# A change to a kernel

A Trainium2 kernel in raw Bass. Each change is traced through the code before it is run; then its result is given, and at the end why.

## The inputs

From the reference program:

~~~python
kernel_name = 'mk_conv_preact_d1_conv_nchw384_r2_6287c4'
_drawn_inputs = setup_inputs
def setup_inputs(seed: int=0):
    np.random.seed(seed)
    _w = jnp.asarray
    def _rec_inputs():
        import jax
        import jax.numpy as jnp
        _gk = jax.random.key(seed)
        x = -0.0001538 + 1 * jax.random.normal(jax.random.fold_in(_gk, 1), (16, 192, 32, 32), jnp.float32)
        return x
    x = _rec_inputs()
    def _L0_conv_setup():
        import jax, jax.numpy as jnp
        import numpy as np
        DIM = 192
        DIM_HEAD = 32
        NUM_HEAD = DIM // DIM_HEAD
        SCALE = DIM_HEAD ** (-0.5)
        key = jax.random.key(seed)
        k1, k2, k3, k4 = jax.random.split(key, 4)
        x = jax.random.normal(k1, (16, DIM, 32, 32), dtype=jnp.float32)
        qkv_w = jax.random.normal(k2, (3 * DIM, DIM), dtype=jnp.float32) * DIM ** (-0.5)
        proj_w = jax.random.normal(k3, (DIM, DIM), dtype=jnp.float32) * DIM ** (-0.5)
        proj_b = jax.random.normal(k4, (DIM,), dtype=jnp.float32) * 0.01
        return {'x': x, 'qkv_w': qkv_w, 'proj_w': proj_w, 'proj_b': proj_b}
    _L0_conv_all = _L0_conv_setup()
    _L0_conv_in = {k: v for k, v in _L0_conv_all.items() if k in ('qkv_w', 'proj_w', 'proj_b')}
    del _L0_conv_all
    return {'x': x, 'L0_conv_qkv_w': _L0_conv_in['qkv_w'], 'L0_conv_proj_w': _L0_conv_in['proj_w'], 'L0_conv_proj_b': _L0_conv_in['proj_b']}
def setup_inputs(seed=0):
    import zlib
    import numpy as np
    out = dict(_drawn_inputs(seed))
    spreads = {}
    factors = {'L0_conv_proj_b': 6.007}
    for name, (base, spread) in spreads.items():
        noise = np.random.default_rng([zlib.crc32(name.encode()), seed]).standard_normal(out[name].shape)
        drawn = base * np.exp(spread * noise) if base else spread * noise
        out[name] = jnp.asarray(drawn.astype(out[name].dtype))
    for name, factor in factors.items():
        out[name] = (out[name] * factor).astype(out[name].dtype)
    return out
~~~

## The kernel

This version passes the check below. Parts that the changes do not touch are left out, as marked.

~~~python
from contextlib import ExitStack
from math import sqrt
import numpy as np
import concourse.bass as bass
from concourse import mybir
F32 = mybir.dt.float32
F16 = mybir.dt.float16
ALU = mybir.AluOpType
ACT = mybir.ActivationFunctionType
AX_X = mybir.AxisListType.X
BATCH = 16
C = 192
H = W = 32
N = H * W
HEADS = 6
D = C // HEADS
GROUPS = 32
GROUP = C // GROUPS
EPS = 1e-5
SCALE = D ** -0.5
P = 128
HALF = 512
HALVES = N // HALF
TILES = N // P
PAIRS = HEADS // 2
SLOTS = PAIRS * TILES
CB = C - P
SCORE_UNITS = 4
SCORE_BANKS = 3
MAX_BANKS = 3
MAX_UNITS = SCORE_UNITS * SLOTS // MAX_BANKS
RING = 4
PAIR_RING = 4
STACK = 3 * D
SHIFTED = STACK + 2
SHIFT = 2.0 ** 15
LIMIT = 8192.0
XHAT_MAX = sqrt(GROUP * N)
PROJ_LIMIT = 64.0
LEAD = 12
SHIFT_SLOTS = {5: 1, 13: 2, 21: 0}
STATS_AT = ((8, 1), (9, 1), (10, 1), (11, 1))
STATS_OUT_SLOT, STATS_IN_SLOT = 18, 20
AGGREGATE_AT = (22, 2)
RSTD_SLOT = 23
NORM_OUT_SLOT, NORM_IN_SLOT = 0, 1
XHAT_AT = ((3, 3), (4, 1), (5, 3), (6, 1), (6, 3), (7, 3), (9, 1), (9, 3))
XLO_SLOTS = (8, 10)
QK_FIRST_SLOTS = (12, 13, 14, 15, 16, 17)
QK_SECOND_SLOTS = (19, 21, 22)
V_SECOND_SLOTS = (10, 13, 14, 15)
SHIFT_FIRST_SLOTS = {20: 0}
SHIFT_LAST_SLOTS = {4: 1, 12: 2}
XHAT_SECOND_AT = ((16, 1), (16, 3), (17, 1), (17, 3), (18, 1), (18, 3), (19, 1), (19, 3))
XLO_SECOND_SLOTS = (18, 20)
RSTD_SECOND_SLOT = 11
STACK_FIRST_SLOTS = {16: 0, 18: 1, 20: 2}
NORM_SECOND_SLOTS = (17, 19)
LOAD_SECOND_SLOT = 23
V_SLOTS = (7, 8, 9, 11)
QK_SLOTS = (12, 15, 19)
QK_LATE_SLOTS = (3, 4, 6)
PROJ_SLOTS = (17, 20, 22)
SUMS_SLOTS = {10: 0, 18: 1, 2: 2}
EXTRA_SLOTS = (*SHIFT_SLOTS, *V_SLOTS, *QK_SLOTS, *QK_LATE_SLOTS, *PROJ_SLOTS, *SUMS_SLOTS)
assert len(set(EXTRA_SLOTS)) == len(EXTRA_SLOTS)
STACK_SLOTS = {7: 0, 9: 1, 11: 2}
QK_READERS = ((0, 1), (0, 2), (1, 2))
LOAD_SLOT = 10
PAIR = 2
PAIRS_A_HEAD = TILES // PAIR
BIAS_AT = ((10, 1), (11, 3))
QUAD_AT = 1
ADDED = (2, 4, 8, 10)
READY = (2, 6, 8, 10)
HEADS_TAKEN = TILES
SUMS_SPREAD = TILES + 4
INVERTED = TILES + 5
INV_SPREAD = TILES + 6
INV_GATHERED = TILES + 7
DIVIDED = TILES + 10
MOVED = (23, 22, 22)
VALUES_UNIT, HEADS_UNIT = 2, 3
SHIFT_UNIT = 3
STATS = 4
GROUP_STEPS = 3
XHAT = 8
LO = 2
MOVE = 16
ATTN_MOVES = 4
LAST = PAIRS * BATCH - 1
BLOCKS = 3
Y_MOVES = 3
STACK_MOVES = 6
# ... lines 95 to 97 left out
        self.parity = at % 2
# ... lines 99 to 102 left out
        self.first, self.second = at == -2, at == -1
# ... lines 104 to 127 left out
    def maxed(self, s):
        if s < SLOTS - LEAD:
            return (self.b, self.parity, s + LEAD) if self.attend else None
        return (self.b + 1, 1 - self.parity, s + LEAD - SLOTS) if self.follow else None
# ... lines 132 to 135 left out
    def made(self, i):
        return (self.b + 2, self.parity) if i < len(self.qk_slots) else (self.b + 1, 1 - self.parity)
    def ordinal(self, slot):
        return self.extras + sum(self.extra(s) is not None for s in range(slot))
    def due(self, s, offset, every):
        at = s - offset
        if at % every == 0 and at >= 0 and self.attend:
            return [(self.b, self.parity, at // every)]
        if at % every == 0 and -SLOTS <= at < 0 and self.tail and not (self.closing and at == -every):
            return [(self.b - 1, 1 - self.parity, (at + SLOTS) // every)]
        return []
    def moved(self, s):
        return [x for p in range(PAIRS) for x in self.due(s, MOVED[p], TILES) if x[2] == p]
SPREAD = 4 * HALF // P
SETUP = 19
def run_steps(step):
    extras = 0
    for at in range(-3, BATCH + 1):
        st = Step(at, at, extras)
        step(st)
        extras = st.ordinal(SLOTS)
    return extras
def due(count):
    return count > 0
def group_norm_attention(nc, x, qkv_wT, proj_wT, proj_b, identity, out):
    with ExitStack() as ctx:
        def sb(name, shape, dt):
            return ctx.enter_context(nc.sbuf_tensor(name, shape, dt))
        def psum(name, shape):
            return ctx.enter_context(nc.psum_tensor(name, shape, F32))
        def sem(name):
            return ctx.enter_context(nc.semaphore(name))
        scores_ps = psum("scores_ps", [P, SCORE_BANKS, HALF])
        max_ps = psum("max_ps", [P, MAX_BANKS, HALF])
        extra_ps = psum("extra_ps", [P, HALF])
        heads_ps = psum("heads_ps", [P, HALF])
        q_stack = sb("q_stack", [P, 2, HEADS, N], F16)
        k_stack = sb("k_stack", [P, 2, HEADS, N], F16)
        v_sb = sb("v_sb", [P, 2, TILES, C], F32)
        probs = sb("probs", [P, 2, RING, N], F32)
        prob_pairs = sb("prob_pairs", [P, 2, PAIR_RING, N], F32)
# ... lines 177 to 181 left out
        qk_hi = sb("qk_hi", [P, 3, N], F16)
        qk_lo = sb("qk_lo", [P, 3, N], F16)
# ... lines 184 to 187 left out
        inv_rows = nc.dram_tensor("inv_rows", (4, HALF), F32, kind="Internal").ap()
# ... lines 189 to 193 left out
        attn_a_lo = sb("attn_a_lo", [P, N], F16)
        attn_b = sb("attn_b", [P, N], F16)
        x_res = sb("x_res", [P, BLOCKS, HALF], F32)
        w_f32 = prob_pairs[:, 0, 0:2, 0:3 * C]
        wp_f32 = prob_pairs[:, 0, 2:4, 0:C]
        w_abs = prob_pairs[:, 1, 0:2, 0:3 * C]
        wp_abs = prob_pairs[:, 1, 2:4, 0:C]
        w_hi = sb("w_hi", [P, 2, 3 * C], F16)
        w_lo = sb("w_lo", [P, 2, 3 * C], F16)
        wp_hi = sb("wp_hi", [P, 2, C], F16)
        wp_lo = sb("wp_lo", [P, 2, C], F16)
        bias = sb("bias", [P, 2], F32)
        ident = sb("ident", [P, P], F32)
        ones = sb("ones", [P, P], F32)
        l1_max = sb("l1_max", [P, 4], F32)
        unscale = sb("unscale", [P, 4], F32)
        rescale = sb("rescale", [P, 4], F32)
        proj_unscale = sb("proj_unscale", [P, 1], F32)
        exp_scale = sb("exp_scale", [P, 1], F32)
        half_stats = sb("half_stats", [P, 2, HALVES, 6], F32)
        stats_rows = nc.dram_tensor("stats_rows", (C, 6 * HALVES), F32, kind="Internal").ap()
        group_stats = sb("group_stats", [GROUPS, GROUP * 6 * HALVES], F32)
        group_mv = sb("group_mv", [GROUPS, 2], F32)
        var_eps = sb("var_eps", [GROUPS, 1], F32)
        neg_mu = sb("neg_mu", [GROUPS, 1], F32)
        minus_half = sb("minus_half", [GROUPS, 1], F32)
        group_norm = sb("group_norm", [GROUPS, 2], F32)
        norm_rows = nc.dram_tensor("norm_rows", (C, 2), F32, kind="Internal").ap()
        chan_norm = sb("chan_norm", [P, 2, 2, 2], F32)
        half_max = sb("half_max", [P, 2, TILES, HALVES], F32)
        neg_max = sb("neg_max", [P, 2 * TILES], F32)
        shift_rows = sb("shift_rows", [2 * TILES, 2, P], F16)
        const_loaded = sem("const_loaded")
        setup = sem("setup")
        l1_ready = sem("l1_ready")
        shift_set = sem("shift_set")
        x_loaded = [sem(f"x_loaded{i}") for i in range(2)]
        stats_step = sem("stats_step")
        stats_out = sem("stats_out")
        stats_in = sem("stats_in")
        stats_seen = sem("stats_seen")
        group_step = sem("group_step")
        rstd_step = sem("rstd_step")
        norm_out = sem("norm_out")
        norm_in = sem("norm_in")
# ... lines 239 to 267 left out
        def qk_bank(st, i):
            if not st.first or i == 0:
                return extra_ps[:, :]
            return heads_ps[:, :] if i == 1 else (scores_ps[:, i - 2, :] if i < 5 else max_ps[:, 0, :])
# ... lines 272 to 278 left out
        def _(sp):
            def load_x(j):
                sp.dma_start(x_sb[:, j % 2, 0, :], x[j, 0:P, :]).then_inc(x_loaded[j % 2], MOVE)
                for r in range(2):
                    sp.dma_start(x_sb[CB * r:CB * (r + 1), j % 2, 1, :], x[j, P:C, :]).then_inc(x_loaded[j % 2], MOVE)
            load_x(0)
            sp.dma_start(w_f32[:, 0, :], qkv_wT[0:P, :]).then_inc(const_loaded, MOVE)
            for r in range(2):
                sp.dma_start(w_f32[CB * r:CB * (r + 1), 1, :], qkv_wT[P:C, :]).then_inc(const_loaded, MOVE)
            sp.dma_start(wp_f32[:, 0, :], proj_wT[0:P, :]).then_inc(const_loaded, MOVE)
            for r in range(2):
                sp.dma_start(wp_f32[CB * r:CB * (r + 1), 1, :], proj_wT[P:C, :]).then_inc(const_loaded, MOVE)
            sp.dma_start(bias[:, :], proj_b).then_inc(const_loaded, MOVE)
            sp.dma_start(ident[:, :], identity).then_inc(const_loaded, MOVE)
            load_x(1)
            def write_stats(j):
                sp.wait_ge(stats_step, STATS * (j + 1))
                if due(j):
                    sp.wait_ge(stats_in, MOVE * j)
                for t, rows in enumerate((P, CB)):
                    sp.dma_start(stats_rows[P * t:P * t + rows, :],
                                 half_stats[0:rows, t, :, :].rearrange("p a b -> p (a b)")
                                 ).then_inc(stats_out, MOVE)
            def read_stats(j):
                sp.wait_ge(stats_out, 2 * MOVE * (j + 1))
                if due(j):
                    sp.wait_ge(group_step, GROUP_STEPS * j)
                sp.dma_start(group_stats[:, :],
                             stats_rows[:, :].rearrange("(g c) k -> g (c k)", c=GROUP)
                             ).then_inc(stats_in, MOVE)
            def write_norm(j):
                sp.wait_ge(rstd_step, 2 * (j + 1))
                if due(j):
                    sp.wait_ge(norm_in, 3 * MOVE * j)
                sp.dma_start(norm_rows[:, :].rearrange("(g c) k -> g c k", c=GROUP),
                             group_norm[:, :].unsqueeze(1).broadcast_to([GROUPS, GROUP, 2])
                             ).then_inc(norm_out, MOVE)
            def read_norm(j):
                sp.wait_ge(norm_out, MOVE * (j + 1))
                if due(j - 1):
                    sp.wait_ge(xhat_ready, XHAT * (j - 1))
                sp.dma_start(chan_norm[:, j % 2, 0, :], norm_rows[0:P, :]).then_inc(norm_in, MOVE)
                for r in range(2):
                    sp.dma_start(chan_norm[CB * r:CB * (r + 1), j % 2, 1, :],
                                 norm_rows[P:C, :]).then_inc(norm_in, MOVE)
            write_stats(0)
            read_stats(0)
            write_norm(0)
            write_stats(1)
            read_norm(0)
            read_stats(1)
            def stack_pair(par, p):
                for stack, row, parts in ((q_stack, 2 * D * p, (qk_hi, qk_lo, qk_hi)),
                                          (k_stack, C + 2 * D * p, (qk_hi, qk_hi, qk_lo))):
                    for n, part in enumerate(parts):
                        sp.dma_start(stack[D * n:D * (n + 1), par, 2 * p:2 * p + 2, :],
                                     part[row % P:row % P + 2 * D, row // P, :]).then_inc(stacked[p], MOVE)
            def step(st):
                b = st.b
                for s in range(SLOTS):
# ... lines 339 to 345 left out
                        read_stats(b + 3)
                    if st.first and s in STACK_FIRST_SLOTS:
                        sp.wait_ge(extra_freed, st.ordinal(s))
                        stack_pair(st.parity, STACK_FIRST_SLOTS[s])
                    if st.first and s == NORM_SECOND_SLOTS[0]:
                        write_norm(1)
                    if st.first and s == NORM_SECOND_SLOTS[1]:
                        read_norm(1)
                    if s in STACK_SLOTS and st.late:
                        sp.wait_ge(extra_freed, st.ordinal(QK_LATE_SLOTS[-1]) + 1)
# ... lines 356 to 407 left out
            for half in range(HALVES):
                sp.dma_start(out[BATCH - 1, P:C, HALF * half:HALF * (half + 1)],
                             x_res[CB * half:CB * (half + 1), 2, :]).then_inc(y_stored, MOVE)
            sp.wait_ge(y_stored, MOVE * (Y_MOVES * (BATCH - 1) + 2 * HALVES))
        @block.tensor
        def _(pe):
            pe.wait_ge(setup, 5)
            for i in range(4):
                ps = extra_ps[:, 0:C] if i == 3 else (scores_ps[:, i, 0:C] if i < 2 else max_ps[:, 0, 0:C])
                w = (wp_abs[:, :, :] if i == 3 else w_abs[:, :, C * i:C * (i + 1)])
                pe.matmul(ps, ones[:, :], w[:, 0, :], start=True, stop=False)
                last = pe.matmul(ps, ones[0:CB, :], w[0:CB, 1, :], start=False, stop=True)
            last.then_inc(l1_ready, 1)
            def in_groups(to, weights, moving, start, stop):
                for at in range(0, weights.shape[-1], D):
                    last = pe.matmul(to[at:at + D, :], weights[:, at:at + D], moving, start=start, stop=stop)
                return last
# ... lines 425 to 444 left out
            def fill(st, s, part):
# ... lines 446 to 450 left out
                if kind == "shift" and part == 0:
                    pe.wait_ge(neg_max_ready, PAIRS * st.shifted(i)[0] + i + 1)
                    last = pe.transpose(extra_ps[0:2 * TILES, 0:P], neg_max[:, :], ident[:, :])
                elif kind == "qk":
                    t, half = divmod(i, 2)
                    j, par = st.made(i)
                    if i == 0 and part == 0:
                        pe.wait_ge(xlo_ready, LO * (j + 1))
                    o, n = slice(P * t, P * (t + 1)), slice(HALF * half, HALF * (half + 1))
                    last = product(part, qk_bank(st, i), w_hi[:, :, o], w_lo[:, :, o], xhat_a_hi[:, par, n],
                                   xhat_a_lo[:, par, n], xhat_b[:, par, n])
                elif kind == "v":
                    par, o = 1 - st.parity, slice(2 * C, 3 * C)
                    n = slice(P * (2 * i + part), P * (2 * i + part + 1))
                    to = extra_ps[:, C * part:C * (part + 1)]
                    in_groups(to, xhat_a_hi[:, par, n], w_hi[:, 0, o], True, False)
# ... lines 467 to 513 left out
            def weigh(b, par, s):
# ... lines 515 to 518 left out
                for half in range(HALVES):
                    for a in range(2):
                        at, h = D * (2 * half + a), 2 * p + a
                        last = pe.matmul(heads_ps[at:at + D, :],
                                         v_sb[:, par, tile, D * h:D * (h + 1)],
                                         probs[:, a, s % RING, HALF * half:HALF * (half + 1)],
                                         start=(tile == 0), stop=(tile == TILES - 1))
                last.then_inc(heads_done, 1)
            pe.wait_ge(setup, SETUP)
            pe.wait_ge(shift_set, 1)
            def step(st):
                for s in range(SLOTS):
                    for u in range(SCORE_UNITS):
                        if st.attend:
                            score(st, s, u)
                        if u == VALUES_UNIT:
                            if s == 0 and st.tail:
                                weigh(st.b - 1, 1 - st.parity, SLOTS - 1)
                            elif s > 0 and st.attend:
                                weigh(st.b, st.parity, s - 1)
                        if u == 2 and st.extra(s) is not None and st.extra(s)[0] == "shift":
                            fill(st, s, 0)
                        if st.maxed(s) is not None:
                            row_max(st, s, u)
                        if u >= 2 and st.extra(s) is not None and st.extra(s)[0] != "shift":
                            fill(st, s, u - 2)
# ... lines 545 to 571 left out
        def _(act):
# ... lines 573 to 598 left out
            def split_heads(st, s):
                for j, par, p in st.due(s, DIVIDED + 1, TILES):
                    k = PAIRS * j + p
                    act.wait_ge(divided, k + 1)
                    if due(k):
                        act.wait_ge(attn_moved, MOVE * ATTN_MOVES * k)
                    nc.scalar.copy(heads_hi[:, :], heads_out[:, :]).then_inc(heads_hi_ready, 1)
            def normalise(st, k):
                t, hi, half = k // 4, k // 2 % 2, k % 2
                if k == 0:
                    act.wait_ge(norm_in, 3 * MOVE * (st.b + 3))
                    if due(st.b + 2):
                        act.wait_ge(xlo_ready, LO * (st.b + 2))
                n = slice(HALF * half, HALF * (half + 1))
                to = (xhat[:, t, n], (xhat_a_hi, xhat_b)[t][:, st.parity, n])[hi]
# ... lines 614 to 631 left out
            def step(st):
                for s in range(SLOTS):
                    take(st, s)
                    if st.attend:
                        for u in range(SCORE_UNITS):
                            a, half = divmod(u, 2)
                            g = SCORE_UNITS * (SLOTS * st.b + s) + u
                            if u == 0 and due(SLOTS * st.b + s - RING + 1):
                                act.wait_ge(heads_done, SLOTS * st.b + s - RING + 1)
                                was, q = divmod((s - RING) // PAIR, PAIRS_A_HEAD)
                                act.wait_ge(pairs_added, ADDED[-1] * (PAIRS * st.b + was) + ADDED[q])
                            act.wait_ge(scores_ready, g + 1)
                            nc.scalar.activation(probs[:, a, s % RING, HALF * half:HALF * (half + 1)],
                                                 scores_ps[:, u_bank(s, u), :], ACT.Exp,
                                                 scale=exp_scale[:, 0:1]).then_inc(probs_ready, 1)
                            between(st, s, u)
                    else:
                        for u in range(SCORE_UNITS):
                            between(st, s, u)
# ... lines 651 to 655 left out
        def _(pool):
            nc.gpsimd.memset(k_stack[STACK:SHIFTED, :, :, :], SHIFT).then_inc(shift_set, 1)
            def scale_rows(j):
                pool.wait_ge(group_step, GROUP_STEPS * (j + 1))
                if due(j):
                    pool.wait_ge(norm_out, MOVE * j)
                nc.gpsimd.tensor_tensor(group_norm[:, 0:1], var_eps[:, :], minus_half[:, :],
                                        ALU.pow).then_inc(rstd_step, 1)
                pool.wait_ge(rstd_step, 2 * j + 1)
                nc.gpsimd.tensor_tensor(group_norm[:, 1:2], neg_mu[:, :], group_norm[:, 0:1],
                                        ALU.mult).then_inc(rstd_step, 1)
            def step(st):
                for s in range(SLOTS):
# ... lines 669 to 695 left out
                    if st.attend and s % PAIR == 1 and not (k == LAST and q > QUAD_AT):
# ... lines 697 to 703 left out
                        if q == QUAD_AT:
                            for a in range(2):
                                pool.wait_ge(pairs_added, ADDED[-1] * k + ADDED[q] + a - 1)
                                nc.gpsimd.tensor_tensor(prob_pairs[:, a, q, :], prob_pairs[:, a, q, :],
                                                        prob_pairs[:, a, q - 1, :],
                                                        ALU.add).then_inc(pairs_added, 1)
                    if st.first and s == RSTD_SECOND_SLOT:
                        scale_rows(1)
                    if st.take_stats and s == RSTD_SLOT:
                        scale_rows(st.b + 3)
            scale_rows(0)
            run_steps(step)
        @block.vector
        def _(dve):
            def half_statistics(j, n):
                t, half = divmod(n, 2)
                if n == 0:
                    dve.wait_ge(x_loaded[j % 2], MOVE * 3 * (j // 2 + 1))
                    if due(j):
                        dve.wait_ge(stats_out, 2 * MOVE * j)
                nc.vector.bn_stats(half_stats[:, t, half, :],
                                   x_sb[:, j % 2, t, HALF * half:HALF * (half + 1)]).then_inc(stats_step, 1)
            def statistics(j):
                dve.wait_ge(stats_in, MOVE * (j + 1))
                if due(j):
                    dve.wait_ge(rstd_step, 2 * j)
                dve.sem_inc(stats_seen, 1)
                nc.vector.bn_aggr(group_mv[:, :], group_stats[:, :]).then_inc(group_step, 1)
                dve.wait_ge(group_step, GROUP_STEPS * j + 1)
                nc.vector.tensor_scalar(var_eps[:, :], group_mv[:, 1:2], EPS, None,
                                        ALU.add).then_inc(group_step, 1)
                nc.vector.tensor_scalar(neg_mu[:, :], group_mv[:, 0:1], -1.0, None,
                                        ALU.mult).then_inc(group_step, 1)
            nc.vector.memset(minus_half[:, :], -0.5)
            nc.vector.memset(ones[:, :], 1.0).then_inc(setup, 1)
            for n in range(2 * HALVES):
                half_statistics(0, n)
            dve.wait_ge(const_loaded, MOVE * 8)
            for t in range(2):
                for w, absolute in ((w_f32, w_abs), (wp_f32, wp_abs)):
                    nc.vector.scalar_tensor_tensor(out=absolute[:, t, :], in0=w[:, t, :], scalar=-1.0,
                                                   in1=w[:, t, :], op0=ALU.mult,
                                                   op1=ALU.max).then_inc(setup, 1)
            statistics(0)
            for n in range(2 * HALVES):
                half_statistics(1, n)
            dve.wait_ge(l1_ready, 1)
            nc.vector.tensor_reduce(l1_max[:, 0:2], scores_ps[:, 0:2, 0:C], AX_X, ALU.max).then_inc(setup, 1)
            nc.vector.tensor_reduce(l1_max[:, 2:3], max_ps[:, 0, 0:C], AX_X, ALU.max).then_inc(setup, 1)
            nc.vector.tensor_reduce(l1_max[:, 3:4], extra_ps[:, 0:C], AX_X, ALU.max).then_inc(setup, 1)
            dve.wait_ge(setup, 8)
            nc.vector.tensor_scalar(unscale[:, 0:3], l1_max[:, 0:3], XHAT_MAX / LIMIT, 1e-30,
                                    ALU.mult, ALU.max).then_inc(setup, 1)
            nc.vector.tensor_scalar(unscale[:, 3:4], l1_max[:, 3:4], 1.0 / PROJ_LIMIT, 1e-30,
                                    ALU.mult, ALU.max).then_inc(setup, 1)
            dve.wait_ge(setup, 10)
            nc.vector.reciprocal(rescale[:, :], unscale[:, :]).then_inc(setup, 1)
            nc.vector.tensor_scalar(exp_scale[:, :], unscale[:, 0:1], unscale[:, 1:2], SCALE,
                                    ALU.mult, ALU.mult)
            nc.vector.tensor_scalar(proj_unscale[:, :], unscale[:, 2:3], unscale[:, 3:4], None, ALU.mult)
            dve.wait_ge(setup, 11)
            for i in range(3):
                sec = slice(C * i, C * (i + 1))
                nc.vector.tensor_scalar(w_f32[:, :, sec], w_f32[:, :, sec], rescale[:, i:i + 1], None,
                                        ALU.mult).then_inc(setup, 1)
            nc.vector.tensor_scalar(wp_f32[:, :, :], wp_f32[:, :, :], rescale[:, 3:4], None,
                                    ALU.mult).then_inc(setup, 1)
            dve.wait_ge(setup, 15)
            nc.vector.tensor_copy(w_hi[:, :, :], w_f32[:, :, :]).then_inc(setup, 1)
            nc.vector.tensor_copy(wp_hi[:, :, :], wp_f32[:, :, :]).then_inc(setup, 1)
            dve.wait_ge(setup, 17)
            nc.vector.tensor_tensor(w_lo[:, :, :], w_f32[:, :, :], w_hi[:, :, :], ALU.subtract).then_inc(setup, 1)
            nc.vector.tensor_tensor(wp_lo[:, :, :], wp_f32[:, :, :], wp_hi[:, :, :],
                                    ALU.subtract).then_inc(setup, 1)
            statistics(1)
            def row_max(st, s, u):
                j, par, s = st.maxed(s)
                p, tile = divmod(s, TILES)
# ... lines 782 to 819 left out
            def step(st):
                for s in range(SLOTS):
                    for u in range(SCORE_UNITS):
                        if u == 0 and s > 0 and st.extra(s - 1) is not None and st.extra(s - 1)[0] != "shift":
                            read(st, s - 1)
                        if u == SHIFT_UNIT and st.extra(s) is not None and st.extra(s)[0] == "shift":
                            read(st, s)
                        if st.take_stats and (s, u) in STATS_AT:
                            half_statistics(st.b + 3, STATS_AT.index((s, u)))
                        if st.take_stats and (s, u) == AGGREGATE_AT:
                            statistics(st.b + 3)
                        if st.maxed(s) is not None:
                            row_max(st, s, u)
                    for j, par, p in st.due(s, INVERTED, TILES):
                        k = PAIRS * j + p
                        dve.wait_ge(sums_spread_out, MOVE * (k + 1))
                        if due(k):
                            dve.wait_ge(inv_gathered, MOVE * k)
                        nc.vector.reciprocal(inv_spread[:, :], sums_spread[:, :]).then_inc(inverted, 1)
                    if st.maxed(s) is not None and st.maxed(s)[2] % TILES == TILES - 1:
                        j, par, at = st.maxed(s)
                        for bank in range(MAX_BANKS):
                            dve.wait_ge(max_read[bank], MAX_UNITS * j
                                        + (SCORE_UNITS * (at + 1) - bank + MAX_BANKS - 1) // MAX_BANKS)
                        nc.vector.tensor_reduce(neg_max[:, :],
                                                half_max[:, :, :, :].rearrange("p a t h -> p (a t) h"),
                                                AX_X, ALU.max, negate=True).then_inc(neg_max_ready, 1)
# ... lines 847 to 864 left out
def u_bank(s, u):
    return (SCORE_UNITS * s + u) % SCORE_BANKS
def kernel(x, L0_conv_qkv_w, L0_conv_proj_w, L0_conv_proj_b):
    import concourse.bacc as bacc
    from concourse.bass_utils import run_bass_kernel_spmd
    paired = np.arange(C).reshape(PAIRS, 2, D).transpose(0, 2, 1).reshape(C)
    order = np.concatenate([paired, C + paired, np.arange(2 * C, 3 * C)])
    arrays = {
        "x": np.ascontiguousarray(x).reshape(BATCH, C, N),
        "qkv_wT": np.ascontiguousarray(np.asarray(L0_conv_qkv_w).T[:, order]),
        "proj_wT": np.ascontiguousarray(np.asarray(L0_conv_proj_w).T),
        "proj_b": np.ascontiguousarray(np.stack([np.asarray(L0_conv_proj_b)[0:P],
                                                np.tile(np.asarray(L0_conv_proj_b)[P:C], 2)], axis=1)),
        "identity": np.eye(P, dtype=np.float32),
    }
    nc = bacc.Bacc("TRN2", target_bir_lowering=False, num_devices=1)
    ins = [nc.dram_tensor(name, a.shape, mybir.dt.from_np(a.dtype), kind="ExternalInput").ap()
           for name, a in arrays.items()]
    out = nc.dram_tensor("out", (BATCH, C, N), F32, kind="ExternalOutput").ap()
# ... lines 884 to 887 left out
~~~

## The check

Each version is built for the chip and then run in the instruction-level simulator with its race detector on. The run must end, and the outputs must be finite and agree with the reference within bounds. A version can fail by a data race, a semaphore race, a deadlock, NaN or inf, wrong values, a read of memory that it has not written, or a refusal by the build. The simulator fills memory that was never written with NaN and refuses most reads of bytes that still belong to an earlier tile.

## Change 1, to the kernel above

~~~diff
--- before.py
+++ after.py
@@ -53,9 +53,11 @@
 SHIFT_LAST_SLOTS = {4: 1, 12: 2}
 XHAT_SECOND_AT = ((16, 1), (16, 3), (17, 1), (17, 3), (18, 1), (18, 3), (19, 1), (19, 3))
 XLO_SECOND_SLOTS = (18, 20)
-RSTD_SECOND_SLOT = 11
-STACK_FIRST_SLOTS = {16: 0, 18: 1, 20: 2}
-NORM_SECOND_SLOTS = (17, 19)
+RSTD_SECOND_SLOT = 2
+STACK_FIRST_SLOTS = {14: (0, (0,)), 16: (0, (1,)), 18: (1,), 20: (2,)}
+STATS_SECOND_SLOT = 17
+AGGREGATE_SECOND_SLOT = 1
+NORM_SECOND_SLOTS = (2, 4)
 LOAD_SECOND_SLOT = 23
 V_SLOTS = (7, 8, 9, 11)
 QK_SLOTS = (12, 15, 19)
@@ -147,7 +149,7 @@
     def moved(self, s):
         return [x for p in range(PAIRS) for x in self.due(s, MOVED[p], TILES) if x[2] == p]
 SPREAD = 4 * HALF // P
-SETUP = 19
+FIRST_AGGREGATED, FIRST_SPREAD = 2, 5
 def run_steps(step):
     extras = 0
     for at in range(-3, BATCH + 1):
@@ -157,7 +159,7 @@
     return extras
 def due(count):
     return count > 0
-def group_norm_attention(nc, x, qkv_wT, proj_wT, proj_b, identity, out):
+def group_norm_attention(nc, x, qkv_wT, proj_wT, proj_b, group_mean, identity, out):
     with ExitStack() as ctx:
         def sb(name, shape, dt):
             return ctx.enter_context(nc.sbuf_tensor(name, shape, dt))
@@ -194,10 +196,10 @@
         attn_a_lo = sb("attn_a_lo", [P, N], F16)
         attn_b = sb("attn_b", [P, N], F16)
         x_res = sb("x_res", [P, BLOCKS, HALF], F32)
-        w_f32 = prob_pairs[:, 0, 0:2, 0:3 * C]
-        wp_f32 = prob_pairs[:, 0, 2:4, 0:C]
-        w_abs = prob_pairs[:, 1, 0:2, 0:3 * C]
-        wp_abs = prob_pairs[:, 1, 2:4, 0:C]
+        w_f32 = prob_pairs[:, 0, 0:2, 0:4 * C]
+        w_abs = prob_pairs[:, 1, 0, 0:4 * C]
+        w_sum = prob_pairs[:, 1, 1, 0:4 * C]
+        means = probs[:, 0, 0:2, 0:2 * P]
         w_hi = sb("w_hi", [P, 2, 3 * C], F16)
         w_lo = sb("w_lo", [P, 2, 3 * C], F16)
         wp_hi = sb("wp_hi", [P, 2, C], F16)
@@ -216,16 +218,27 @@
         group_mv = sb("group_mv", [GROUPS, 2], F32)
         var_eps = sb("var_eps", [GROUPS, 1], F32)
         neg_mu = sb("neg_mu", [GROUPS, 1], F32)
-        minus_half = sb("minus_half", [GROUPS, 1], F32)
+        minus_half = sb("minus_half", [P, 2], F32)
+        first_stats = sb("first_stats", [P, 2, 2], F32)
+        first_offset = sb("first_offset", [P, 2], F32)
+        first_square = sb("first_square", [P, 2], F32)
+        first_var = sb("first_var", [P, 2], F32)
         group_norm = sb("group_norm", [GROUPS, 2], F32)
         norm_rows = nc.dram_tensor("norm_rows", (C, 2), F32, kind="Internal").ap()
         chan_norm = sb("chan_norm", [P, 2, 2, 2], F32)
         half_max = sb("half_max", [P, 2, TILES, HALVES], F32)
         neg_max = sb("neg_max", [P, 2 * TILES], F32)
         shift_rows = sb("shift_rows", [2 * TILES, 2, P], F16)
+        means_loaded = sem("means_loaded")
+        weights_loaded = sem("weights_loaded")
         const_loaded = sem("const_loaded")
         setup = sem("setup")
         l1_ready = sem("l1_ready")
+        qk_weights = sem("qk_weights")
+        other_weights = sem("other_weights")
+        first_step = sem("first_step")
+        first_mean = sem("first_mean")
+        first_norm = sem("first_norm")
         shift_set = sem("shift_set")
         x_loaded = [sem(f"x_loaded{i}") for i in range(2)]
         stats_step = sem("stats_step")
@@ -282,54 +295,48 @@
                 for r in range(2):
                     sp.dma_start(x_sb[CB * r:CB * (r + 1), j % 2, 1, :], x[j, P:C, :]).then_inc(x_loaded[j % 2], MOVE)
             load_x(0)
-            sp.dma_start(w_f32[:, 0, :], qkv_wT[0:P, :]).then_inc(const_loaded, MOVE)
-            for r in range(2):
-                sp.dma_start(w_f32[CB * r:CB * (r + 1), 1, :], qkv_wT[P:C, :]).then_inc(const_loaded, MOVE)
-            sp.dma_start(wp_f32[:, 0, :], proj_wT[0:P, :]).then_inc(const_loaded, MOVE)
-            for r in range(2):
-                sp.dma_start(wp_f32[CB * r:CB * (r + 1), 1, :], proj_wT[P:C, :]).then_inc(const_loaded, MOVE)
+            sp.dma_start(means, group_mean).then_inc(means_loaded, MOVE)
+            for w, cols in ((qkv_wT, slice(0, 3 * C)), (proj_wT, slice(3 * C, 4 * C))):
+                sp.dma_start(w_f32[:, 0, cols], w[0:P, :]).then_inc(weights_loaded, MOVE)
+                for r in range(2):
+                    sp.dma_start(w_f32[CB * r:CB * (r + 1), 1, cols], w[P:C, :]).then_inc(weights_loaded, MOVE)
             sp.dma_start(bias[:, :], proj_b).then_inc(const_loaded, MOVE)
             sp.dma_start(ident[:, :], identity).then_inc(const_loaded, MOVE)
             load_x(1)
             def write_stats(j):
                 sp.wait_ge(stats_step, STATS * (j + 1))
-                if due(j):
-                    sp.wait_ge(stats_in, MOVE * j)
+                if due(j - 1):
+                    sp.wait_ge(stats_in, MOVE * (j - 1))
                 for t, rows in enumerate((P, CB)):
                     sp.dma_start(stats_rows[P * t:P * t + rows, :],
                                  half_stats[0:rows, t, :, :].rearrange("p a b -> p (a b)")
                                  ).then_inc(stats_out, MOVE)
             def read_stats(j):
-                sp.wait_ge(stats_out, 2 * MOVE * (j + 1))
-                if due(j):
-                    sp.wait_ge(group_step, GROUP_STEPS * j)
+                sp.wait_ge(stats_out, 2 * MOVE * j)
+                if due(j - 1):
+                    sp.wait_ge(group_step, GROUP_STEPS * (j - 1))
                 sp.dma_start(group_stats[:, :],
                              stats_rows[:, :].rearrange("(g c) k -> g (c k)", c=GROUP)
                              ).then_inc(stats_in, MOVE)
             def write_norm(j):
-                sp.wait_ge(rstd_step, 2 * (j + 1))
-                if due(j):
-                    sp.wait_ge(norm_in, 3 * MOVE * j)
+                sp.wait_ge(rstd_step, 2 * j)
+                if due(j - 1):
+                    sp.wait_ge(norm_in, 3 * MOVE * (j - 1))
                 sp.dma_start(norm_rows[:, :].rearrange("(g c) k -> g c k", c=GROUP),
                              group_norm[:, :].unsqueeze(1).broadcast_to([GROUPS, GROUP, 2])
                              ).then_inc(norm_out, MOVE)
             def read_norm(j):
-                sp.wait_ge(norm_out, MOVE * (j + 1))
+                sp.wait_ge(norm_out, MOVE * j)
                 if due(j - 1):
                     sp.wait_ge(xhat_ready, XHAT * (j - 1))
                 sp.dma_start(chan_norm[:, j % 2, 0, :], norm_rows[0:P, :]).then_inc(norm_in, MOVE)
                 for r in range(2):
                     sp.dma_start(chan_norm[CB * r:CB * (r + 1), j % 2, 1, :],
                                  norm_rows[P:C, :]).then_inc(norm_in, MOVE)
-            write_stats(0)
-            read_stats(0)
-            write_norm(0)
             write_stats(1)
-            read_norm(0)
-            read_stats(1)
-            def stack_pair(par, p):
-                for stack, row, parts in ((q_stack, 2 * D * p, (qk_hi, qk_lo, qk_hi)),
-                                          (k_stack, C + 2 * D * p, (qk_hi, qk_hi, qk_lo))):
+            def stack_pair(par, p, of=(0, 1)):
+                both = ((q_stack, 2 * D * p, (qk_hi, qk_lo, qk_hi)), (k_stack, C + 2 * D * p, (qk_hi, qk_hi, qk_lo)))
+                for stack, row, parts in (both[i] for i in of):
                     for n, part in enumerate(parts):
                         sp.dma_start(stack[D * n:D * (n + 1), par, 2 * p:2 * p + 2, :],
                                      part[row % P:row % P + 2 * D, row // P, :]).then_inc(stacked[p], MOVE)
@@ -346,10 +353,12 @@
                         read_stats(b + 3)
                     if st.first and s in STACK_FIRST_SLOTS:
                         sp.wait_ge(extra_freed, st.ordinal(s))
-                        stack_pair(st.parity, STACK_FIRST_SLOTS[s])
-                    if st.first and s == NORM_SECOND_SLOTS[0]:
+                        stack_pair(st.parity, *STACK_FIRST_SLOTS[s])
+                    if st.first and s == STATS_SECOND_SLOT:
+                        read_stats(1)
+                    if st.second and s == NORM_SECOND_SLOTS[0]:
                         write_norm(1)
-                    if st.first and s == NORM_SECOND_SLOTS[1]:
+                    if st.second and s == NORM_SECOND_SLOTS[1]:
                         read_norm(1)
                     if s in STACK_SLOTS and st.late:
                         sp.wait_ge(extra_freed, st.ordinal(QK_LATE_SLOTS[-1]) + 1)
@@ -411,12 +420,19 @@
             sp.wait_ge(y_stored, MOVE * (Y_MOVES * (BATCH - 1) + 2 * HALVES))
         @block.tensor
         def _(pe):
-            pe.wait_ge(setup, 5)
-            for i in range(4):
-                ps = extra_ps[:, 0:C] if i == 3 else (scores_ps[:, i, 0:C] if i < 2 else max_ps[:, 0, 0:C])
-                w = (wp_abs[:, :, :] if i == 3 else w_abs[:, :, C * i:C * (i + 1)])
-                pe.matmul(ps, ones[:, :], w[:, 0, :], start=True, stop=False)
-                last = pe.matmul(ps, ones[0:CB, :], w[0:CB, 1, :], start=False, stop=True)
+            pe.wait_ge(means_loaded, MOVE)
+            for step_done, column in ((FIRST_AGGREGATED, 0), (FIRST_SPREAD, 1)):
+                pe.wait_ge(first_step, step_done)
+                for t in range(2):
+                    to, o = heads_ps[:, 2 * column + t:2 * column + t + 1], slice(P * t, P * (t + 1))
+                    pe.matmul(to, means[:, 0, o], first_stats[:, 0, column:column + 1], start=True, stop=False)
+                    last = pe.matmul(to, means[0:CB, 1, o], first_stats[0:CB, 1, column:column + 1],
+                                     start=False, stop=True)
+                last.then_inc(first_mean, 1)
+            pe.wait_ge(setup, 4)
+            for i in range(2):
+                last = pe.matmul(scores_ps[:, i, 0:2 * C], ones[:, :], w_sum[:, 2 * C * i:2 * C * (i + 1)],
+                                 start=True, stop=True)
             last.then_inc(l1_ready, 1)
             def in_groups(to, weights, moving, start, stop):
                 for at in range(0, weights.shape[-1], D):
@@ -455,11 +471,15 @@
                     t, half = divmod(i, 2)
                     j, par = st.made(i)
                     if i == 0 and part == 0:
+                        if st.first:
+                            pe.wait_ge(qk_weights, 1)
                         pe.wait_ge(xlo_ready, LO * (j + 1))
                     o, n = slice(P * t, P * (t + 1)), slice(HALF * half, HALF * (half + 1))
                     last = product(part, qk_bank(st, i), w_hi[:, :, o], w_lo[:, :, o], xhat_a_hi[:, par, n],
                                    xhat_a_lo[:, par, n], xhat_b[:, par, n])
                 elif kind == "v":
+                    if st.second and i == 0 and part == 0:
+                        pe.wait_ge(other_weights, 1)
                     par, o = 1 - st.parity, slice(2 * C, 3 * C)
                     n = slice(P * (2 * i + part), P * (2 * i + part + 1))
                     to = extra_ps[:, C * part:C * (part + 1)]
@@ -524,7 +544,7 @@
                                          probs[:, a, s % RING, HALF * half:HALF * (half + 1)],
                                          start=(tile == 0), stop=(tile == TILES - 1))
                 last.then_inc(heads_done, 1)
-            pe.wait_ge(setup, SETUP)
+            pe.wait_ge(const_loaded, 2 * MOVE)
             pe.wait_ge(shift_set, 1)
             def step(st):
                 for s in range(SLOTS):
@@ -606,7 +626,10 @@
             def normalise(st, k):
                 t, hi, half = k // 4, k // 2 % 2, k % 2
                 if k == 0:
-                    act.wait_ge(norm_in, 3 * MOVE * (st.b + 3))
+                    if st.first:
+                        act.wait_ge(first_norm, 2)
+                    else:
+                        act.wait_ge(norm_in, 3 * MOVE * (st.b + 2))
                     if due(st.b + 2):
                         act.wait_ge(xlo_ready, LO * (st.b + 2))
                 n = slice(HALF * half, HALF * (half + 1))
@@ -656,12 +679,12 @@
         def _(pool):
             nc.gpsimd.memset(k_stack[STACK:SHIFTED, :, :, :], SHIFT).then_inc(shift_set, 1)
             def scale_rows(j):
-                pool.wait_ge(group_step, GROUP_STEPS * (j + 1))
-                if due(j):
-                    pool.wait_ge(norm_out, MOVE * j)
-                nc.gpsimd.tensor_tensor(group_norm[:, 0:1], var_eps[:, :], minus_half[:, :],
+                pool.wait_ge(group_step, GROUP_STEPS * j)
+                if due(j - 1):
+                    pool.wait_ge(norm_out, MOVE * (j - 1))
+                nc.gpsimd.tensor_tensor(group_norm[:, 0:1], var_eps[:, :], minus_half[0:GROUPS, 0:1],
                                         ALU.pow).then_inc(rstd_step, 1)
-                pool.wait_ge(rstd_step, 2 * j + 1)
+                pool.wait_ge(rstd_step, 2 * (j - 1) + 1)
                 nc.gpsimd.tensor_tensor(group_norm[:, 1:2], neg_mu[:, :], group_norm[:, 0:1],
                                         ALU.mult).then_inc(rstd_step, 1)
             def step(st):
@@ -707,11 +730,17 @@
                                 nc.gpsimd.tensor_tensor(prob_pairs[:, a, q, :], prob_pairs[:, a, q, :],
                                                         prob_pairs[:, a, q - 1, :],
                                                         ALU.add).then_inc(pairs_added, 1)
-                    if st.first and s == RSTD_SECOND_SLOT:
+                    if st.second and s == RSTD_SECOND_SLOT:
                         scale_rows(1)
                     if st.take_stats and s == RSTD_SLOT:
                         scale_rows(st.b + 3)
-            scale_rows(0)
+            pool.wait_ge(shift_set, 1)
+            pool.wait_ge(first_step, FIRST_SPREAD + 2)
+            nc.gpsimd.tensor_tensor(chan_norm[:, 0, :, 0], first_var[:, :], minus_half[:, :],
+                                    ALU.pow).then_inc(first_norm, 1)
+            pool.wait_ge(first_norm, 1)
+            nc.gpsimd.tensor_tensor(chan_norm[:, 0, :, 1], first_offset[:, :], chan_norm[:, 0, :, 0],
+                                    ALU.mult).then_inc(first_norm, 1)
             run_steps(step)
         @block.vector
         def _(dve):
@@ -719,17 +748,19 @@
                 t, half = divmod(n, 2)
                 if n == 0:
                     dve.wait_ge(x_loaded[j % 2], MOVE * 3 * (j // 2 + 1))
-                    if due(j):
-                        dve.wait_ge(stats_out, 2 * MOVE * j)
+                    if j == 1:
+                        dve.wait_ge(first_step, FIRST_AGGREGATED)
+                    elif due(j):
+                        dve.wait_ge(stats_out, 2 * MOVE * (j - 1))
                 nc.vector.bn_stats(half_stats[:, t, half, :],
                                    x_sb[:, j % 2, t, HALF * half:HALF * (half + 1)]).then_inc(stats_step, 1)
             def statistics(j):
-                dve.wait_ge(stats_in, MOVE * (j + 1))
-                if due(j):
-                    dve.wait_ge(rstd_step, 2 * j)
+                dve.wait_ge(stats_in, MOVE * j)
+                if due(j - 1):
+                    dve.wait_ge(rstd_step, 2 * (j - 1))
                 dve.sem_inc(stats_seen, 1)
                 nc.vector.bn_aggr(group_mv[:, :], group_stats[:, :]).then_inc(group_step, 1)
-                dve.wait_ge(group_step, GROUP_STEPS * j + 1)
+                dve.wait_ge(group_step, GROUP_STEPS * (j - 1) + 1)
                 nc.vector.tensor_scalar(var_eps[:, :], group_mv[:, 1:2], EPS, None,
                                         ALU.add).then_inc(group_step, 1)
                 nc.vector.tensor_scalar(neg_mu[:, :], group_mv[:, 0:1], -1.0, None,
@@ -738,44 +769,66 @@
             nc.vector.memset(ones[:, :], 1.0).then_inc(setup, 1)
             for n in range(2 * HALVES):
                 half_statistics(0, n)
-            dve.wait_ge(const_loaded, MOVE * 8)
             for t in range(2):
-                for w, absolute in ((w_f32, w_abs), (wp_f32, wp_abs)):
-                    nc.vector.scalar_tensor_tensor(out=absolute[:, t, :], in0=w[:, t, :], scalar=-1.0,
-                                                   in1=w[:, t, :], op0=ALU.mult,
-                                                   op1=ALU.max).then_inc(setup, 1)
-            statistics(0)
-            for n in range(2 * HALVES):
-                half_statistics(1, n)
+                dve.wait_ge(stats_step, HALVES * (t + 1))
+                nc.vector.bn_aggr(first_stats[:, t, :],
+                                  half_stats[:, t, :, :].rearrange("p a b -> p (a b)")).then_inc(first_step, 1)
+            dve.wait_ge(weights_loaded, 6 * MOVE)
+            nc.vector.scalar_tensor_tensor(out=w_abs, in0=w_f32[:, 1, :], scalar=-1.0, in1=w_f32[:, 1, :],
+                                           op0=ALU.mult, op1=ALU.max).then_inc(setup, 1)
+            dve.wait_ge(first_mean, 1)
+            nc.vector.tensor_tensor(first_offset[:, :], first_stats[:, :, 0], heads_ps[:, 0:2],
+                                    ALU.subtract).then_inc(first_step, 1)
+            dve.wait_ge(first_step, FIRST_AGGREGATED + 1)
+            nc.vector.tensor_tensor(first_square[:, :], first_offset[:, :], first_offset[:, :],
+                                    ALU.mult).then_inc(first_step, 1)
+            dve.wait_ge(first_step, FIRST_AGGREGATED + 2)
+            nc.vector.tensor_tensor(first_stats[:, :, 1], first_stats[:, :, 1], first_square[:, :],
+                                    ALU.add).then_inc(first_step, 1)
+            nc.vector.scalar_tensor_tensor(out=w_sum, in0=w_f32[:, 0, :], scalar=-1.0, in1=w_f32[:, 0, :],
+                                           op0=ALU.mult, op1=ALU.max).then_inc(setup, 1)
+            dve.wait_ge(setup, 3)
+            nc.vector.scalar_tensor_tensor(out=w_sum, in0=w_abs, scalar=0.5, in1=w_sum,
+                                           op0=ALU.mult, op1=ALU.add).then_inc(setup, 1)
+            dve.wait_ge(first_mean, 2)
+            nc.vector.tensor_scalar(first_offset[:, :], heads_ps[:, 0:2], -1.0, None, ALU.mult).then_inc(first_step, 1)
+            nc.vector.tensor_scalar(first_var[:, :], heads_ps[:, 2:4], EPS, None, ALU.add).then_inc(first_step, 1)
             dve.wait_ge(l1_ready, 1)
-            nc.vector.tensor_reduce(l1_max[:, 0:2], scores_ps[:, 0:2, 0:C], AX_X, ALU.max).then_inc(setup, 1)
-            nc.vector.tensor_reduce(l1_max[:, 2:3], max_ps[:, 0, 0:C], AX_X, ALU.max).then_inc(setup, 1)
-            nc.vector.tensor_reduce(l1_max[:, 3:4], extra_ps[:, 0:C], AX_X, ALU.max).then_inc(setup, 1)
-            dve.wait_ge(setup, 8)
+            for i in range(2):
+                nc.vector.tensor_reduce(l1_max[:, 2 * i:2 * i + 2],
+                                        scores_ps[:, i, 0:2 * C].rearrange("p (s c) -> p s c", s=2), AX_X,
+                                        ALU.max).then_inc(setup, 1)
+            dve.wait_ge(setup, 6)
             nc.vector.tensor_scalar(unscale[:, 0:3], l1_max[:, 0:3], XHAT_MAX / LIMIT, 1e-30,
                                     ALU.mult, ALU.max).then_inc(setup, 1)
             nc.vector.tensor_scalar(unscale[:, 3:4], l1_max[:, 3:4], 1.0 / PROJ_LIMIT, 1e-30,
                                     ALU.mult, ALU.max).then_inc(setup, 1)
-            dve.wait_ge(setup, 10)
+            dve.wait_ge(setup, 8)
             nc.vector.reciprocal(rescale[:, :], unscale[:, :]).then_inc(setup, 1)
+            dve.wait_ge(setup, 9)
+            for i in range(4):
+                sec = slice(C * i, C * (i + 1))
+                nc.vector.tensor_scalar(w_f32[:, :, sec], w_f32[:, :, sec], rescale[:, i:i + 1], None,
+                                        ALU.mult).then_inc(setup, 1)
+                if i == 1:
+                    dve.wait_ge(setup, 11)
+                    nc.vector.tensor_copy(w_hi[:, :, 0:2 * C], w_f32[:, :, 0:2 * C]).then_inc(setup, 1)
+                    dve.wait_ge(setup, 12)
+                    nc.vector.tensor_tensor(w_lo[:, :, 0:2 * C], w_f32[:, :, 0:2 * C], w_hi[:, :, 0:2 * C],
+                                            ALU.subtract).then_inc(qk_weights, 1)
             nc.vector.tensor_scalar(exp_scale[:, :], unscale[:, 0:1], unscale[:, 1:2], SCALE,
                                     ALU.mult, ALU.mult)
             nc.vector.tensor_scalar(proj_unscale[:, :], unscale[:, 2:3], unscale[:, 3:4], None, ALU.mult)
-            dve.wait_ge(setup, 11)
-            for i in range(3):
-                sec = slice(C * i, C * (i + 1))
-                nc.vector.tensor_scalar(w_f32[:, :, sec], w_f32[:, :, sec], rescale[:, i:i + 1], None,
-                                        ALU.mult).then_inc(setup, 1)
-            nc.vector.tensor_scalar(wp_f32[:, :, :], wp_f32[:, :, :], rescale[:, 3:4], None,
-                                    ALU.mult).then_inc(setup, 1)
-            dve.wait_ge(setup, 15)
-            nc.vector.tensor_copy(w_hi[:, :, :], w_f32[:, :, :]).then_inc(setup, 1)
-            nc.vector.tensor_copy(wp_hi[:, :, :], wp_f32[:, :, :]).then_inc(setup, 1)
-            dve.wait_ge(setup, 17)
-            nc.vector.tensor_tensor(w_lo[:, :, :], w_f32[:, :, :], w_hi[:, :, :], ALU.subtract).then_inc(setup, 1)
-            nc.vector.tensor_tensor(wp_lo[:, :, :], wp_f32[:, :, :], wp_hi[:, :, :],
-                                    ALU.subtract).then_inc(setup, 1)
-            statistics(1)
+            dve.wait_ge(setup, 14)
+            nc.vector.tensor_copy(w_hi[:, :, 2 * C:3 * C], w_f32[:, :, 2 * C:3 * C]).then_inc(setup, 1)
+            nc.vector.tensor_copy(wp_hi[:, :, :], w_f32[:, :, 3 * C:4 * C]).then_inc(setup, 1)
+            for n in range(2 * HALVES):
+                half_statistics(1, n)
+            dve.wait_ge(setup, 16)
+            nc.vector.tensor_tensor(w_lo[:, :, 2 * C:3 * C], w_f32[:, :, 2 * C:3 * C], w_hi[:, :, 2 * C:3 * C],
+                                    ALU.subtract)
+            nc.vector.tensor_tensor(wp_lo[:, :, :], w_f32[:, :, 3 * C:4 * C], wp_hi[:, :, :],
+                                    ALU.subtract).then_inc(other_weights, 1)
             def row_max(st, s, u):
                 j, par, s = st.maxed(s)
                 p, tile = divmod(s, TILES)
@@ -826,6 +879,8 @@
                             read(st, s)
                         if st.take_stats and (s, u) in STATS_AT:
                             half_statistics(st.b + 3, STATS_AT.index((s, u)))
+                        if st.second and (s, u) == (AGGREGATE_SECOND_SLOT, 0):
+                            statistics(1)
                         if st.take_stats and (s, u) == AGGREGATE_AT:
                             statistics(st.b + 3)
                         if st.maxed(s) is not None:
@@ -869,12 +924,19 @@
     from concourse.bass_utils import run_bass_kernel_spmd
     paired = np.arange(C).reshape(PAIRS, 2, D).transpose(0, 2, 1).reshape(C)
     order = np.concatenate([paired, C + paired, np.arange(2 * C, 3 * C)])
+    same = np.where(np.arange(C)[:, None] // GROUP == np.arange(C)[None, :] // GROUP,
+                    np.float32(1.0 / GROUP), np.float32(0.0))
+    to = np.concatenate([np.arange(P), np.arange(P, C), np.arange(P, C)])
+    means = np.zeros((P, 2, 2 * P), np.float32)
+    means[:, 0, :] = same[0:P][:, to]
+    means[0:CB, 1, :] = same[P:C][:, to]
     arrays = {
         "x": np.ascontiguousarray(x).reshape(BATCH, C, N),
         "qkv_wT": np.ascontiguousarray(np.asarray(L0_conv_qkv_w).T[:, order]),
         "proj_wT": np.ascontiguousarray(np.asarray(L0_conv_proj_w).T),
         "proj_b": np.ascontiguousarray(np.stack([np.asarray(L0_conv_proj_b)[0:P],
                                                 np.tile(np.asarray(L0_conv_proj_b)[P:C], 2)], axis=1)),
+        "group_mean": means,
         "identity": np.eye(P, dtype=np.float32),
     }
     nc = bacc.Bacc("TRN2", target_bir_lowering=False, num_devices=1)
~~~

### Trace

1. The diff, in order.
 - Slot tables: `RSTD_SECOND_SLOT` 11→2. `STACK_FIRST_SLOTS` splits pair 0 into q at 14 and k at 16. `STATS_SECOND_SLOT` is 17, `AGGREGATE_SECOND_SLOT` is 1, `NORM_SECOND_SLOTS` is (2, 4).
 - `SETUP` goes; `FIRST_AGGREGATED, FIRST_SPREAD = 2, 5` arrive. A `group_mean` argument is added.
 - `w_f32` is 4*C wide, `w_abs` and `w_sum` lie in `prob_pairs[:, 1]`, and `means` lies in `probs`.
 - `minus_half` is [P, 2], with four small tiles and seven semaphores added.
 - SP: new load order; the counts of `write_stats`, `read_stats`, `write_norm` and `read_norm` drop by one image; `stack_pair` takes `of`; image 1's moves are rescheduled.
 - PE: group-mean matmuls into `heads_ps`, L1 matmuls from `w_sum`, waits on `qk_weights`, `other_weights` and `const_loaded`.
 - ACT: `first_norm`. Pool: image 0's `chan_norm`. DVE: the setup is rewritten. Host: the `group_mean` array.

2. Shapes of the aliases. `prob_pairs` rows hold 1024 floats and 4*C = 768 fits. `means` is [P, 2, 256], the host's `means` is (128, 2, 256). The array order x, qkv_wT, proj_wT, proj_b, group_mean, identity matches the signature. The call is left out, so how it passes them is not seen. Growth is tens of bytes per partition.

3. Setup counts on DVE. `ones` 1, `w_abs` 2, `w_sum` 3, `wait_ge(setup, 3)`, in-place `w_sum` 4. PE waits 4. Two reduces give 5 and 6, wait 6. `unscale` 7 and 8, wait 8. `reciprocal` 9, wait 9. Sections 0 and 1 give 10 and 11, wait 11, `w_hi` 12, wait 12, then `qk_weights`. Sections 2 and 3 give 13 and 14, wait 14, copies 15 and 16, wait 16. Each same-engine read-after-write has its wait, which the Trainium skill's VectorE page requires.

4. Are the L1 sums right? Block 1 holds its 64 rows twice, so `scalar=0.5` times |w1| summed over 128 partitions counts each once. `scores_ps[:, i, 0:2 * C]` is 384 floats, within a bank. i=0 gives q and k, i=1 gives v and proj; the `(s c)` reduce fills `l1_max` 0..1 and 2..3. The values match the old ones.

5. Group statistics of image 0. `bn_aggr` for t=0 waits `stats_step` 2, for t=1 waits 4; n = 0,1 are t=0, n = 2,3 are t=1. All 128 rows of t=1 are loaded, twice 64. `first_step` becomes 2. PE waits `means_loaded` 16 and 2, and writes `heads_ps` columns 0 and 1; `first_mean` 1. DVE: offset 3, square 4, the sum into `first_stats[:, :, 1]` 5, each behind its wait. PE waits 5, writes columns 2 and 3; `first_mean` 2. DVE then `first_offset` 6, `first_var` 7; Pool waits 5+2 = 7. The mean of (var + offset²) over six equal-sized channels is the group variance.

6. Does a second `start=True` in the bank damage columns 0 and 1? Each starting matmul clears has_written bits over the bank and quadrants. The PSUM page says only bits are cleared, not data, and each column's pair is finished before the next start. DVE's later read of `heads_ps[:, 0:2]` finds the means.

7. Do PE and DVE meet in that bank? DVE's first read increments `first_step` to 3, PE's second round needs 5, and DVE's second read needs `first_mean` 2. The next PE write there is qk unit 1, after unit 0 waited `qk_weights`, which follows both reads on DVE. `scores_ps` units 2 and 3 likewise follow the reduces. No collision.

8. Pool. `pow` on [128, 2] writes `chan_norm[:, 0, :, 0]`; `wait_ge(first_norm, 1)`; the product is written; `first_norm` 2. ACT waits 2 in `st.first`, b = -2, image 0, parity 0. `minus_half` carries no increment, but precedes `first_step` 7 on strictly FIFO DVE, with `stats_step` and `setup` waits met by later instructions between.

9. Counts without image 0. j=1: `write_stats` waits `stats_step` 8 (4+4). `read_stats` waits 32; DVE waits `stats_in` 16, `group_step` 1; Pool waits `group_step` 3, `rstd_step` 1; `write_norm` waits 2; `read_norm` waits `norm_out` 16; ACT at b=-1 waits `norm_in` 48*1. j=2: `write_stats` 12 and `stats_in` 16; `half_statistics` `stats_out` 32; `read_stats` 64 and `group_step` 3; `statistics` 32 and `rstd_step` 2; `scale_rows` 6 and `norm_out` 16; `write_norm` 4 and `norm_in` 48; ACT at b=0 waits 96. j=15: `stats_out` 480, `norm_in` 720 at b=13. All are attainable and complete multiples.

10. Does `half_statistics(1, ...)` overwrite `half_stats` too soon? It waits `first_step` 2, when both aggregations are done. Image 0 is never sent to DRAM, so no DMA reads it.

11. Is there a cycle? SP blocks on `stats_step` 8; DVE needs x(0), weights and x(1), all issued earlier by SP. SP at second slot 2 needs Pool at second slot 2, which needs DVE at second slot 1, which needs `read_stats(1)`, issued at first slot 17. First's stack moves at 18 and 20 precede it on SP and need only `extra_freed`. No loop in the printed lines.

12. Early stack move. At 14, `st.ordinal(14)` counts slots 12 and 13, qk units 0 and 1 (t=0, both halves). The move reads `qk_hi` and `qk_lo` rows 0..63 of block 0. At 16 the k row is 192: block 1, rows 64..127, units 2 and 3, ordinal four. At 18, blocks 0 and 2, six units. `stacked[0]` still gets 3+3 moves. The hidden `read` supplies `extra_freed`; the same exact margin is used for slots 16 and 18.

13. Removed PE wait on 19. Weights for q and k: `qk_weights`. For v and proj: `other_weights` at the first v unit, in the second step; `w_lo` for v has no increment but precedes the `wp_lo` one on FIFO DVE. Projection comes later on PE. `ident` and `bias`: `const_loaded` 32 of 2 moves. `exp_scale` and `proj_unscale` precede `other_weights`, and ACT's Exp follows PE scores. `means` in `probs` was read before that, as was `w_f32`.

14. `stats_seen` now ends at 15 rather than 16. No printed line waits on it; Pool's and SP's left-out lines cannot be judged.

15. Weighing. No fault is found in the printed lines. The riskiest new access is DVE's second read of `heads_ps[:, 0:2]` beside PE's column-1 group, closed by `dve.wait_ge(first_mean, 2)` and by bits alone being cleared. The remaining doubt is an unseen waiter on a shifted count. The forecast is that the version passes.

Verdict before the run: it passes the check (chance of passing: 83 in 100).

### Result

The version passed the check. It also gave the right result on a Trainium2 chip.

## Why change 1 passed

A near version failed with a data race:

~~~text
RaceCondition: Serialization hazard (Pool instruction with Q7 core 0 writing SBUF partitions 96-111 then Pool instruction with Q7 core 6 writing SBUF partitions 96-111): the earlier instruction is Pool instruction #5 and engine Pool is only synchronized with Pool instructions through #4 when the current instruction issues; two Q7 cores both reading, or both writing, the same 16 SBUF partitions at the same time can corrupt data and hang the Pool engine (seen on trn2 hardware). Make the Pool engine wait for the earlier instruction's completion before it issues the current one.
Earlier instruction:
[cut]
~~~

From that version to this one:

~~~diff
--- before.py
+++ after.py
@@ -735,4 +735,5 @@
                     if st.take_stats and s == RSTD_SLOT:
                         scale_rows(st.b + 3)
+            pool.wait_ge(shift_set, 1)
             pool.wait_ge(first_step, FIRST_SPREAD + 2)
             nc.gpsimd.tensor_tensor(chan_norm[:, 0, :, 0], first_var[:, :], minus_half[:, :],
~~~

The place that could break is Pool's first pair of instructions. `nc.gpsimd.memset(k_stack[STACK:SHIFTED, :, :, :], SHIFT)` covers partitions 96 and 97. Q7 cores are counted from the operand's start, so core 0 serves 96-111 there. The new `pow` into `chan_norm[:, 0, :, 0]` spans 128 partitions from 0, so core 6 serves 96-111.

The message's rule is that two cores must not write the same 16 partitions unless Pool waits for the earlier instruction. The Trainium skill's GPSIMD page adds that program order is no barrier between the cores. `pool.wait_ge(first_step, FIRST_SPREAD + 2)` follows only DVE, PE and load work. None of that depends on the memset, because PE waits for `shift_set` only later.

`pool.wait_ge(shift_set, 1)` waits for the memset's own increment and closes the gap. The near version lacks exactly that line, and its message names core 0, then core 6, on 96-111. The one added line waits on the memset's own semaphore and nothing else, so the earlier instruction, Pool #5, is this memset.

In the kernel before the change `scale_rows(0)` came next on Pool. It uses `GROUPS` = 32 partitions from 0, so it never reached 96-111. The printed wide `prob_pairs` adds come after scores, which PE issues only after `pe.wait_ge(shift_set, 1)`.

The trace in hindsight. The forecast was right. The verdict rested on steps 3 to 13, whose recounted values hold: `setup` 16, `first_step` 7, `first_norm` 2, `norm_in` 720 at b=13. The trace nevertheless missed the deciding line: step 8 covers Pool's two new instructions without the memset ahead of them or `pool.wait_ge(shift_set, 1)`, and step 15 names a `heads_ps` read as riskiest. Step 12 leaned on the left-out `read` for `extra_freed`, and step 14 left `stats_seen` open; the pass settles both for this checker, and the chip run gave the right result.

To carry over. When a change widens a Pool instruction or gives it another start partition, map each operand's cores from its start partition against the preceding Pool instructions, and find a wait on the earlier one's own semaphore wherever different cores meet on the same 16 partitions.
